# A change to a kernel

A Trainium2 kernel in raw Bass. Each change is traced through the code before it is run; then its result is given, and at the end why.

## The inputs

From the reference program:

~~~python
kernel_name = 'mk_perceiver_d4_seqx_r4_e7b688'
~~~

The reference program's inputs, by name, type and shape:

~~~text
x: float32 [32, 32, 256]
ctx_1024: float32 [32, 257, 256]
mask_BxS2_ff1: float32 [32, 257]
L0_xattn_wq: float32 [256, 256]
L0_xattn_wk: float32 [256, 256]
L0_xattn_wv: float32 [256, 256]
L0_xattn_ln_gamma: float32 [256]
L0_xattn_ln_beta: float32 [256]
L0_xattn_dense_w: float32 [256, 256]
L0_xattn_dense_b: float32 [256]
L0_attn_W_Q: float32 [256, 256]
L0_attn_W_K: float32 [256, 256]
L0_attn_W_V: float32 [256, 256]
L0_attn_W_O: float32 [256, 256]
L0_ffn_scale: float32 [256]
L0_ffn_centroids: float32 [8, 256]
L0_ffn_up_w: float32 [8, 256, 1024]
L0_ffn_down_w: float32 [8, 512, 256]
L1_xattn_ln_g: float32 [256]
L1_xattn_ln_b: float32 [256]
L1_xattn_cln_g: float32 [256]
L1_xattn_cln_b: float32 [256]
L1_xattn_Wq: float32 [256, 1024]
L1_xattn_Wkv: float32 [256, 128]
L1_xattn_Wo: float32 [1024, 256]
L1_xattn_Wff1: float32 [256, 2048]
L1_xattn_Wff2: float32 [1024, 256]
L1_attn_W_attn: float32 [1536, 256]
L1_attn_W_proj: float32 [256, 1024]
L1_ffn_gate_w: float32 [8, 256]
L1_ffn_gate_b: float32 [8]
L1_ffn_w1: float32 [8, 256, 1024]
L1_ffn_b1: float32 [8, 1024]
L1_ffn_w3: float32 [8, 256, 1024]
L1_ffn_b3: float32 [8, 1024]
L1_ffn_w2: float32 [8, 512, 256]
L1_ffn_b2: float32 [8, 256]
L1_ffn_sw1: float32 [256, 1024]
L1_ffn_sb1: float32 [1024]
L1_ffn_sw3: float32 [256, 1024]
L1_ffn_sb3: float32 [1024]
L1_ffn_sw2: float32 [512, 256]
L1_ffn_sb2: float32 [256]
L2_xattn_Wq: float32 [256, 256]
L2_xattn_bq: float32 [256]
L2_xattn_Wk: float32 [256, 256]
L2_xattn_bk: float32 [256]
L2_xattn_Wv: float32 [256, 256]
L2_xattn_bv: float32 [256]
L2_xattn_Wo: float32 [256, 256]
L2_xattn_bo: float32 [256]
L2_attn_w_q: float32 [256, 256]
L2_attn_w_k: float32 [256, 64]
L2_attn_w_v: float32 [256, 64]
L2_attn_w_o: float32 [256, 256]
L2_ffn_gate_w: float32 [8, 256]
L2_ffn_expert_w: float32 [8, 256, 256]
L3_xattn_Wq: float32 [256, 512]
L3_xattn_Wkv: float32 [256, 1024]
L3_xattn_Wout: float32 [512, 256]
L3_xattn_gm: float32 [256]
L3_xattn_bm: float32 [256]
L3_xattn_gl: float32 [256]
L3_xattn_bl: float32 [256]
L3_attn_Wq: float32 [256, 256]
L3_attn_Wk: float32 [256, 256]
L3_attn_Wv: float32 [256, 256]
L3_attn_gq: float32 [16]
L3_attn_gk: float32 [16]
L3_attn_Wo: float32 [256, 256]
L3_attn_bo: float32 [256]
L3_attn_ln_w: float32 [256]
L3_attn_ln_b: float32 [256]
L3_ffn_Wg: float32 [256, 6]
L3_ffn_bg: float32 [6]
L3_ffn_W1: float32 [6, 256, 512]
L3_ffn_b1: float32 [6, 512]
L3_ffn_W2: float32 [6, 512, 256]
L3_ffn_b2: float32 [6, 256]
~~~

## The kernel

This version passes the check below. Parts that the changes do not touch are left out, as marked.

~~~python
from contextlib import ExitStack
import concourse.bass as bass
import numpy as np
from concourse import mybir
F32 = mybir.dt.float32
ALU = mybir.AluOpType
ACT = mybir.ActivationFunctionType
AX = mybir.AxisListType
P = 128
B, S, D = 32, 32, 256
CTX = 257
NT = B * S // P
C = D // P
TB = P // S
# ... lines 15 to 24 left out
        self.X = self.sb("X", [P, NT, D])
# ... lines 26 to 31 left out
        self.before = self.consts[:, 2 * P:2 * P + NT * NT].rearrange("p (a b) -> p a b", b=NT)
# ... lines 33 to 45 left out
        self.PS = es.enter_context(nc.psum_tensor("PS", [P, 8, 512], F32))
# ... lines 47 to 53 left out
        self.norm = Norm(self)
# ... lines 55 to 78 left out
        self.mem, self.at = core.weights[layer % 2], after_slots(layer)
    def take(self, *shape):
        n = 1
        for s in shape:
            n *= s
        out = self.mem[:, self.at:self.at + n]
        self.at += n
        assert self.at <= self.mem.shape[1], self.at
        if len(shape) == 2:
            out = out.rearrange("p (a b) -> p a b", b=shape[1])
        elif len(shape) == 3:
            out = out.rearrange("p (a b c) -> p a b c", b=shape[1], c=shape[2])
        return out
def load_weights(core, sp, layer):
    w, mem = core.dram[f"pack{layer}"], core.weights[layer % 2]
    at = after_slots(layer)
# ... lines 95 to 117 left out
        self.core = core
# ... lines 119 to 165 left out
    def take(self, dve, written, tiles):
        c, nc = self.core, self.core.nc
        if written is not None:
            c.dve_step(dve, written)
        for t in tiles:
            done = nc.vector.bn_stats(c.stats[:, t, :], c.X[:, t, :])
        c.dve_step(dve, done)
        for t in tiles:
            nc.vector.bn_aggr(c.moments[:, t, :], c.stats[:, t, :])
        self.taken = True
# ... lines 176 to 196 left out
        self.core = core
# ... lines 198 to 206 left out
        for half in range(2):
# ... lines 208 to 225 left out
        for half in range(2):
# ... lines 227 to 238 left out
        for half in range(2):
# ... lines 240 to 248 left out
    def ready(self, eng, key, half=1):
# ... lines 250 to 256 left out
    def __init__(self, core, es, name, kind, scale, kv_heads=16):
        self.core, self.name, self.kind, self.scale = core, name, kind, scale
# ... lines 259 to 272 left out
        self.qk_copied, self.v_copied = sem("qk_copied"), sem("v_copied")
# ... lines 274 to 278 left out
        self.probsT_done, self.out_done, self.inverted, self.normed = sem("probsT_done"), sem("out_done"), sem("inverted"), sem("rows_normed")
        self.out_copied, self.proj_done, self.added = sem("out_copied"), sem("proj_done"), sem("added")
    def project(self, pe, xT, xT_v, wqk, wv, tiles):
        nc, PS = self.core.nc, self.core.PS
        for t in tiles:
            if t >= 2:
                pe.wait_ge(self.qk_copied, t - 1)
            for c in range(C):
                last = nc.tensor.matmul(PS[:, 4 + t % 2, 0:self.width], xT[:, c, t * P:(t + 1) * P], wqk[:, c, :], start=(c == 0), stop=(c == 1))
            last.then_inc(self.qk_done, 1)
            if t >= 2:
                pe.wait_ge(self.v_copied, t - 1)
            for c in range(C):
                last = nc.tensor.matmul(PS[:, 6 + t % 2, 0:16 * self.kv_heads], xT_v[:, c, t * P:(t + 1) * P], wv[:, c, :], start=(c == 0), stop=(c == 1))
            last.then_inc(self.v_done, 1)
    def turn_tensor(self, pe, half):
        nc, PS = self.core.nc, self.core.PS
# ... lines 296 to 313 left out
        nc, PS = self.core.nc, self.core.PS
# ... lines 315 to 322 left out
        nc, PS = self.core.nc, self.core.PS
# ... lines 324 to 328 left out
        nc, PS = self.core.nc, self.core.PS
# ... lines 330 to 350 left out
    def values(self, t):
        rows = self.V[:, t, :].rearrange("p (h d) -> p h d", d=16)
        return rows if self.kv_heads == 16 else bcast(rows, 2, 16 // self.kv_heads)
# ... lines 354 to 367 left out
    def out_bank(self, t):
        return self.core.PS[:, 4 + t % 2, 0:16 * 17].rearrange("p (n d) -> p n d", d=17)
    def attend_tensor(self, pe, wo):
        nc, PS, HT = self.core.nc, self.core.PS, self.core.HT
# ... lines 372 to 381 left out
        def weigh(t):
            pe.wait_ge(self.probsT_done, t + 1)
            pe.wait_ge(self.blocks_done, t + 1)
            if self.shared_blocks:
                pe.wait_ge(self.last_block_done, t + 1)
            if t >= 2:
                pe.wait_ge(self.normed, t - 1)
            for n in range(4):
                out = PS[:, 4 + t % 2, 0:16 * 17].rearrange("p (c b e d) -> p c b e d", c=C, b=TB, e=2)[:, n // 2, :, n % 2, :]
                for g in range(4):
                    last = nc.tensor.matmul(out[32 * g:32 * (g + 1)], self.probsT[t % 2][:, 4 * n + g, :],
                                            self.blocks[t % 3][:, 4 * n + g].rearrange("p b d -> p (b d)"), start=True, stop=True)
            last.then_inc(self.out_done, 1)
# ... lines 395 to 415 left out
        nc, PS = self.core.nc, self.core.PS
# ... lines 417 to 485 left out
        nc, PS, X = self.core.nc, self.core.PS, self.core.X
# ... lines 487 to 534 left out
class Rotation:
    def __init__(self, core, es, at, pairs, cos, sin, rows_ready):
        self.core, self.at, self.pairs, self.rows_ready = core, at, pairs, rows_ready
# ... lines 538 to 541 left out
        for k, half in enumerate(self.pairs(self.at.raw[:, t, :])):
# ... lines 543 to 555 left out
    def combine(self, dve, t):
        nc, at = self.core.nc, self.at
# ... lines 558 to 560 left out
        if at.kv_heads == 16:
            first, second = self.pairs(at.QK[:, t, :])
# ... lines 563 to 566 left out
        first, second = self.pairs(at.Q[:, t, :])
        nc.vector.tensor_tensor(first, cosines[:, 0, 0:16], sines[:, 1, 0:16], ALU.subtract)
        nc.vector.tensor_tensor(second, cosines[:, 1, 0:16], sines[:, 0, 0:16], ALU.add)
        first, second = (half.rearrange("p (k r) d -> p k r d", r=each) for half in self.pairs(at.K[:, t, :]))
# ... lines 571 to 576 left out
class Places:
    def __init__(self, core, es, name, experts, choices):
        self.core, self.E, self.K, self.T = core, experts, choices, choices * NT + experts - 1
        E, T = self.E, self.T
        sb = lambda x, shape, dt=F32: es.enter_context(core.nc.sbuf_tensor(f"{name}_{x}", shape, dt))
        self.ones = sb("ones", [P, P])
        self.tile_counts, self.before = sb("tile_counts", [P, NT, E]), sb("before", [P, NT, E])
        self.pairs = sb("pairs", [P, NT, E, NT])
        self.count, self.tiles, self.start = sb("count", [P, E]), sb("tiles", [P, E]), sb("start", [P, E])
# ... lines 586 to 589 left out
        self.counted, self.done = core.sem(f"{name}_counted"), core.sem(f"{name}_weights_placed")
# ... lines 591 to 601 left out
        nc, PS, n = self.core.nc, self.core.PS, NT * self.E
# ... lines 603 to 607 left out
        nc, PS, E = self.core.nc, self.core.PS, self.E
# ... lines 609 to 621 left out
        earlier = self.pairs[:, 1, :, 0:E]
# ... lines 623 to 652 left out
    def mark_columns(self, dve, columns):
# ... lines 654 to 661 left out
        for k in range(K):
            tiles = slice(k * NT, (k + 1) * NT)
# ... lines 664 to 669 left out
        nc, PS, N = self.core.nc, self.core.PS, self.K * NT
# ... lines 671 to 675 left out
        nc, PS, T, K = self.core.nc, self.core.PS, self.T, self.K
# ... lines 677 to 692 left out
class SortedExperts:
    def __init__(self, core, es, name, layer, kind, choices, shared=False):
        self.core, self.name, self.kind, self.layer = core, name, kind, layer
        self.E, self.K, self.S = EXPERTS[layer][0] - shared, choices, NT * shared
# ... lines 697 to 708 left out
        self.hidden, self.side = ring("hidden", [P, 4, P]), ring("side", [P, 4, P])
# ... lines 710 to 723 left out
        self.hidden_done, self.down_done, self.out_copied = sem("hidden_done"), sem("down_done"), sem("out_copied")
# ... lines 725 to 735 left out
        out, at = {}, 0
# ... lines 737 to 748 left out
    def over(self, eng, first, turn, last, steps=0):
# ... lines 750 to 767 left out
    def load(self, sp, rows, rows_done):
        S, T, places, dram = self.S, self.T, self.places, self.core.dram
        up_dram, down_dram = (dram[f"experts{self.layer}_{x}"].rearrange("e p n -> (e p) n") for x in ("up", "down"))
        for half in range(2):
            tiles = slice(4 * half, 4 * half + 4)
# ... lines 773 to 798 left out
        nc, S, T, places = self.core.nc, self.S, self.T, self.places
        at = bass.IndirectOffsetOnAxis
# ... lines 801 to 821 left out
        nc, PS, S, U = self.core.nc, self.core.PS, self.S, self.units
# ... lines 823 to 876 left out
        nc, PS = self.core.nc, self.core.PS
# ... lines 878 to 888 left out
    def scalar(self, act, between=lambda n: None):
        nc, PS, S = self.core.nc, self.core.PS, self.S
# ... lines 891 to 896 left out
        def turn(q, j, shared):
# ... lines 898 to 911 left out
            else:
                for u in range(2):
                    act.wait_ge(self.up_done, 2 * n + (u + 1))
                    at_least(act, (self.gate_done, self.hidden_done)[u], n)
                    for m in range(4):
                        nc.scalar.activation(self.side[u][:, m, :], PS[:, 2 * u, m * P:(m + 1) * P], ACT.Identity,
                                             bias=w["b1"][:, 4 * u + m:4 * u + m + 1]).then_inc(self.side_done, 1)
# ... lines 919 to 925 left out
    def vector(self, dve, between=lambda n: None, final=False):
        nc, PS, X, S, step = self.core.nc, self.core.PS, self.core.X, self.S, self.core.dve_step
# ... lines 928 to 973 left out
        for g in range(NT // 2):
            x, tiles = X[:, 2 * g:2 * g + 2, :], (2 * g, 2 * g + 1)
# ... lines 976 to 995 left out
    nc, PS, n = core.nc, core.PS, wg.shape[2]
# ... lines 997 to 1000 left out
    for half in range(2):
# ... lines 1002 to 1007 left out
def over_batches(eng, first, turn, last, enter=None, leave=None):
# ... lines 1009 to 1023 left out
        self.core = core
# ... lines 1025 to 1114 left out
def l0_cross(core, load_next):
    nc, PS, norm, dve_step, act_step = core.nc, core.PS, core.norm, core.dve_step, core.act_step
    R = 32
    PAIRS = P // R
# ... lines 1119 to 1131 left out
    with ExitStack() as es:
# ... lines 1133 to 1165 left out
        out_done, out_std = core.sem("l0x_out_done"), core.sem("l0x_out_std")
# ... lines 1167 to 1216 left out
        def _(pe):
# ... lines 1218 to 1310 left out
            def bias(bank):
                nc.tensor.matmul(PS[:, bank, :].rearrange("p (t d) -> p t d", d=D), core.ident, bcast(dense_b, 1, 2), start=True, stop=False)
            def project(pair, bank):
                for n in range(2):
                    t = 2 * pair + n
                    for c in range(C):
                        last = nc.tensor.matmul(PS[:, bank, n * D:(n + 1) * D], core.HT[:, c, t * P:(t + 1) * P], dense[:, c, :],
                                                start=False, stop=(n == 1 and c == 1))
                last.then_inc(out_done, 1)
# ... lines 1320 to 1376 left out
        def _(act):
# ... lines 1378 to 1393 left out
            def values(b):
                j = b % 2
                act.wait_ge(scale_ready, b + 1)
                if b >= 3:
                    act.wait_ge(kv_done, b - 2)
                for half in range(2):
                    last = nc.scalar.activation(vr[b % 3][:, half, :, 0:R], PS[:, 2 * j + 1, half * D:(half + 1) * D].rearrange("p (m d) -> p m d", d=R),
                                                ACT.Copy, scale=rstd[j][:, 2 * half + 1:2 * half + 2])
                last.then_inc(v_ready, 1)
# ... lines 1403 to 1484 left out
        def _(dve):
# ... lines 1486 to 1496 left out
            def keep(b):
                dve.wait_ge(kv_done, b + 1)
                A, tmp = PS[:, 4 + b % 2, 0:C * RW].rearrange("p (c r) -> p c r", c=C), kv_tmp[b % 2]
                first = nc.vector.tensor_tensor(tmp[:].rearrange("p c (m d) -> p c m d", d=R), bcast(A[:, :, 0:R], 2, PAIRS),
# ... lines 1501 to 1553 left out
            def add_out(pair, bank):
                both = slice(2 * pair, 2 * pair + 2)
                dve.wait_ge(out_std, pair + 1)
                dve_step(dve, nc.vector.reciprocal(orstd[:, both], ostd[:, both]))
                for n in range(2):
                    t = 2 * pair + n
                    last = nc.vector.scalar_tensor_tensor(core.H[:, t, :], PS[:, bank, n * D:(n + 1) * D], orstd[:, t:t + 1], gamma, ALU.mult, ALU.mult)
                dve_step(dve, last)
                return nc.vector.tensor_tensor(core.X[:, both, :], core.H[:, both, :], core.X[:, both, :], ALU.add)
# ... lines 1563 to 1621 left out
def l0_self(core, load_next):
    nc, norm, flip, dve_step = core.nc, core.norm, core.flip, core.dve_step
    w = core.arena(1)
    wqk, wv, wo = w.take(C, 2 * D), w.take(C, D), w.take(C, D)
    cos, sin, causal, side_of, batch_of = w.take(8), w.take(8), w.take(2 * S), w.take(2), w.take(TB)
    with ExitStack() as es:
        at = SelfAttention(core, es, "l0a", "softmax", 16.0 ** -0.5)
# ... lines 1629 to 1675 left out
def l0_feed_forward(core, load_next):
    nc, PS, norm, flip, dve_step = core.nc, core.PS, core.norm, core.flip, core.dve_step
    E = EXPERTS[2][0]
    w = core.arena(2)
    cent, scale, number = w.take(C, E), w.take(D), w.take(E)
    with ExitStack() as es:
# ... lines 1682 to 1716 left out
        def _(act):
# ... lines 1718 to 1722 left out
            nc.scalar.activation(size[:], size[:], ACT.Sqrt, bias=core.eps6, scale=1.0 / D).then_inc(rooted, 1)
# ... lines 1724 to 1760 left out
def l1_cross(core, load_next):
    nc, PS, norm, flip, dve_step, cn = core.nc, core.PS, core.norm, core.flip, core.dve_step, core.ctx_norm
    HB = 8
    DH = 64
    KEYS = 2 * P
    w = core.arena(3)
    wq, wkv, wo = w.take(C, HB * P), w.take(C, 2 * DH), w.take(HB, D)
    ff1, ff2 = w.take(C, 2 * HB * P), w.take(HB, D)
    ln_g, ln_b, cln_g, cln_b = w.take(C), w.take(C), w.take(C), w.take(C)
    scale = DH ** -0.5
    U = 4
    with ExitStack() as es:
# ... lines 1773 to 1775 left out
        QT = sb("QT", [P, B, HB, S])
        hidden = AT = sb("AT", [P, HB, NT * P])
# ... lines 1778 to 1789 left out
        up_done, side_done, hidden_done, ff_done, ff_added = (sem(n) for n in ("up_done", "side_done", "hidden_done", "ff_done", "ff_added"))
# ... lines 1791 to 1794 left out
        kv_done, kv_scaled, odd_in, v_done, v_copied = sem("kv_done"), sem("kv_scaled"), [sem("odd_in0"), sem("odd_in1")], sem("v_done"), sem("v_copied")
        sim_done, top_done, exps_done, total_done, probs_done = (sem(n) for n in ("sim_done", "top_done", "exps_done", "total_done", "probs_done"))
# ... lines 1797 to 1802 stand in the diff
            load_next(sp)
            for b in range(2):
# ... lines 1805 to 1833 left out
        def _(pe):
# ... lines 1835 to 1843 left out
            for n in range(2 * HB):
# ... lines 1845 to 1853 left out
            for n in range(2 * HB):
                m, half = n // 2, n % 2
                if n == 6:
                    pe.wait_ge(q_copied, 2 * HB)
# ... lines 1858 to 1868 left out
                for g in range(2):
                    for c in range(C):
                        done = nc.tensor.matmul(PS[:, 2 * (n % 2) + g, :], ff1[:, c, (g * HB + m) * P:(g * HB + m + 1) * P],
                                                core.HT[:, c, half * 512:(half + 1) * 512], start=(c == 0), stop=(c == 1))
                done.then_inc(up_done, 1)
            def keys_values(b):
                pe.wait_ge(ctxT_in[b % 2], 16 * (b // 2 + 1))
                if b:
                    pe.wait_ge(v_copied, b)
# ... lines 1878 to 1885 left out
            def sim(b):
                pe.wait_ge(kv_scaled, b + 1)
                pe.wait_ge(odd_in[b % 2], 16 * (b // 2 + 1))
                if b:
                    pe.wait_ge(exps_done, 2 * b)
                for n in range(2):
                    for par, kT in enumerate((kvT[b % 2], kT_odd[b % 2])):
                        rows = slice(DH * par, DH * (par + 1))
                        done = nc.tensor.matmul(PS[:, 2 * n + par, 0:CTX], QT[rows, b, 4 * n:4 * n + 4, :].rearrange("p h q -> p (h q)"), kT[rows, :], start=True, stop=True)
                    done.then_inc(sim_done, 1)
            def flip_probs(b):
                if b:
                    pe.wait_ge(pt_copied_act, b)
                    pe.wait_ge(pt_copied_dve, b)
                for n in range(2):
                    pe.wait_ge(probs_done, 2 * b + n + 1)
                    for half in range(2):
                        for u in (2 * n, 2 * n + 1):
                            done = nc.tensor.transpose(PS[:, 4 + half, u * P:(u + 1) * P], probs[b % 2][:, u, half * P:(half + 1) * P], core.ident[:])
                        if n:
                            done.then_inc(pt_done, 1)
            def weigh(b):
                pe.wait_ge(v_copied, b + 1)
                pe.wait_ge(pt_copied_act, b + 1)
# ... lines 1910 to 1915 stand in the diff
                            u = 2 * n + par
                            done = nc.tensor.matmul(PS[DH * par:DH * (par + 1), 7, n * P:(n + 1) * P], V[b % 3][:, half, :], probsT[b % 2][:, half, u * P:(u + 1) * P],
                                                    start=(half == 0), stop=(half == 1))
# ... lines 1919 to 1936 stand in the diff
                if b + 1 < B:
                    sim(b + 1)
# ... lines 1939 to 1954 stand in the diff
            act.wait_ge(core.weights_in[3], 16)
# ... lines 1956 to 1958 left out
            for n in range(2 * HB):
# ... lines 1960 to 1962 left out
            for n in range(2 * HB):
# ... lines 1964 to 1969 left out
            def exps(b):
                for n in range(2):
                    act.wait_ge(top_done, 2 * b + n + 1)
                    for u in (2 * n, 2 * n + 1):
                        done = nc.scalar.activation(probs[b % 2][:, u, :], PS[:, u, 0:CTX], ACT.Exp, bias=top[b % 2][:, u:u + 1], scale=-1.0,
# ... lines 1975 to 1981 left out
            def copy_out(b):
                act.wait_ge(pv_done, b + 1)
                nc.scalar.activation(AT[:, :, b * S:(b + 1) * S], PS[:, 7, 0:2 * P].rearrange("p (m q) -> p m q", m=HB), ACT.Identity, bias=V_lastT[:, b:b + 1]).then_inc(out_copied, 1)
# ... lines 1985 to 1994 left out
        def _(dve):
# ... lines 1996 to 2002 left out
            def make_hidden(n):
                m, half = n // 2, n % 2
                dve.wait_ge(side_done, n + 1)
                nc.vector.tensor_tensor(hidden[:, m, half * 512:(half + 1) * 512], PS[:, 2 * (n % 2), :], side[n % 2], ALU.mult).then_inc(hidden_done, 1)
# ... lines 2007 to 2013 left out
            def scale_keys_values(b):
                dve.wait_ge(kv_done, b + 1)
                dve.wait_ge(rstd_in[b % 2], 16 * (b // 2 + 1))
                if b >= 2:
                    dve.wait_ge(sim_done, 2 * (b - 1))
                    dve.wait_ge(odd_in[b % 2], 16 * (b // 2))
                nc.vector.tensor_tensor(kvT[b % 2][:], PS[:, 6, 0:CTX], rstd[b % 2][:], ALU.mult).then_inc(kv_scaled, 1)
            def copy_values(b):
# ... lines 2022 to 2026 left out
                nc.vector.tensor_tensor(V[b % 3][:], PS[:, 6, 0:2 * P].rearrange("p (h e) -> p h e", h=2)[:, :, DH:P], bcast(less_V[:, b, :], 1, 2), ALU.add).then_inc(v_copied, 1)
# ... lines 2028 to 2040 left out
            for n in range(4, 2 * HB):
                make_hidden(n)
                if n == 6:
# ... lines 2044 to 2060 stand in the diff
                    tops(b + 1)
                copy_probs(b)
                if b + 1 < B:
                    weights(b + 1, 0)
                if b + 3 < B:
                    scale_keys_values(b + 3)
                if b + 1 < B:
# ... lines 2068 to 2078 stand in the diff
    SETS, DH = 4, 16
    QB = SETS * C
    PAIRS = 2 * NT
    w = core.arena(4)
    wq, wk, wv, wo = w.take(C, SETS * D), w.take(C, D), w.take(C, D), w.take(SETS * C, D)
    causal, quarter_of, batch_of = w.take(4 * S), w.take(4), w.take(TB)
# ... lines 2085 to 2089 left out
    with ExitStack() as es:
# ... lines 2091 to 2095 left out
        blocks = two("blocks", [P, 16, TB, 17])
        scores, probs, probsT = (two(n, [P, 2, 16, S]) for n in ("scores", "probs", "probsT"))
        top, inverse = two("top", [P, 2, 16]), two("inverse", [P, 2, 16])
        rows, OT = two("rows", [P, 2, 16, 16]), two("OT", [P, SETS, C, P])
# ... lines 2100 to 2103 left out
        probsT_done, out_done, inverted, normed, turned = (sem(n) for n in ("probsT_done", "out_done", "inverted", "normed", "turned"))
        proj_done, added = sem("proj_done"), sem("added")
# ... lines 2106 to 2108 left out
        def kind_of(m):
            half, at = divmod(m, BLOCKS)
            return half, ("keys", at) if at < C else ("queries", at - C) if at < C + QB else ("values", 4 * half + 2 * (at - C - QB))
# ... lines 2112 to 2125 left out
        def _(pe):
# ... lines 2127 to 2135 left out
            def project(m):
                half, (what, at) = kind_of(m)
                if m >= BLOCKS:
                    copied(m - 1)
                elif m >= 4:
                    copied(m - 4)
                bank = PS[:, bank_of(m), :]
                if what == "values":
                    for t in (at, at + 1):
                        for c in range(C):
                            done = nc.tensor.matmul(bank[:, (t % 2) * D:(t % 2 + 1) * D], core.HT[:, c, t * P:(t + 1) * P], wv[:, c, :],
                                                    start=(c == 0), stop=(c == 1))
                else:
                    weight = wk if what == "keys" else wq
                    for c in range(C):
                        done = nc.tensor.matmul(bank, weight[:, c, at * P:(at + 1) * P], core.HT[:, c, half * 512:(half + 1) * 512], start=(c == 0), stop=(c == 1))
                done.then_inc(block_done, 1)
            def compare(n):
# ... lines 2154 to 2162 left out
                for i in range(2):
                    for c in range(C):
                        for r in range(2):
                            at = slice(64 * r, 64 * (r + 1))
                            for b in range(TB):
                                done = nc.tensor.matmul(PS[b * S:(b + 1) * S, 2 * (n % 2) + r, i * D + c * P:i * D + (c + 1) * P],
                                                        QT[at, C * (2 * (n % 2) + i) + c, t * P + b * S:t * P + (b + 1) * S],
                                                        K4[at, c, TB * t + b].rearrange("p j k -> p (j k)"), start=True, stop=True)
                done.then_inc(scores_done, 1)
            def weigh(n):
                t = n // 2
                pe.wait_ge(probsT_done, n + 1)
                pe.wait_ge(values_spread, t + 1)
                if n:
                    pe.wait_ge(normed, n)
                else:
                    copied(BLOCKS - 1)
                for i in range(2):
                    for m in range(4):
                        out = PS[:, 4 + i, 0:16 * 17].rearrange("p (c b e d) -> p c b e d", c=C, b=TB, e=2)[:, m // 2, :, m % 2, :]
                        for g in range(4):
                            done = nc.tensor.matmul(out[32 * g:32 * (g + 1)], probsT[n % 2][:, i, 4 * m + g, :],
                                                    blocks[t % 2][:, 4 * m + g].rearrange("p b d -> p (b d)"), start=True, stop=True)
                done.then_inc(out_done, 1)
            def combine(n):
# ... lines 2188 to 2196 left out
                if n % 2:
                    done.then_inc(proj_done, 1)
# ... lines 2199 to 2228 left out
        def _(act):
# ... lines 2230 to 2235 left out
            def spread_values(t):
# ... lines 2237 to 2239 left out
                if t >= 2:
                    act.wait_ge(out_done, 2 * (t - 1))
# ... lines 2242 to 2260 left out
        def _(dve):
# ... lines 2262 to 2281 left out
            def invert(n):
                dve.wait_ge(out_done, n + 1)
# ... lines 2284 to 2289 left out
            def turn_probs(n):
                dve.wait_ge(exps_done, n + 1)
                if n >= 2:
                    dve.wait_ge(out_done, n - 1)
                nc.vector.transpose(probsT[n % 2][:].rearrange("p i h k -> p (i h k)"), probs[n % 2][:].rearrange("p i h k -> p (i h k)")).then_inc(probsT_done, 1)
            def turn_rows(n):
                dve.wait_ge(normed, n + 1)
                if n >= 4 and n % 2 == 0:
                    dve.wait_ge(proj_done, n // 2 - 1)
                nc.vector.transpose(OT[n // 2 % 2][:, 2 * (n % 2):2 * (n % 2) + 2].rearrange("p i c q -> p (i c q)"),
                                    rows[n % 2][:].rearrange("p i h d -> p (i h d)")).then_inc(turned, 1)
            def add(t):
                dve.wait_ge(proj_done, t + 1)
# ... lines 2303 to 2322 left out
def l1_feed_forward(core, load_next):
    nc, PS, norm, flip, dve_step = core.nc, core.PS, core.norm, core.flip, core.dve_step
    E = EXPERTS[5][0] - 1
    w = core.arena(5)
    wg, bg, number = w.take(C, E), w.take(E), w.take(E)
    with ExitStack() as es:
# ... lines 2329 to 2331 left out
        first, second, chosen = sb("first", [P, NT, E]), sb("second", [P, NT, E]), sb("chosen", [P, NT, E])
# ... lines 2333 to 2383 left out
        def _(dve):
# ... lines 2385 to 2401 left out
            nc.vector.tensor_tensor(chosen[:], first[:], second[:], ALU.add).then_inc(chosen_done, 1)
# ... lines 2403 to 2418 left out
def l2_cross(core, load_next):
    nc, PS, norm, flip, dve_step = core.nc, core.PS, core.norm, core.flip, core.dve_step
    w = core.arena(6)
    wq, wk, wv, wo = w.take(C, D), w.take(C, D), w.take(C, D), w.take(C, D)
# ... lines 2423 to 2427 left out
    R = 32
    with ExitStack() as es:
# ... lines 2430 to 2432 left out
        queries, AT = sb("queries", [P, B, C, 2, S]), sb("AT", [P, C, NT * P])
# ... lines 2434 to 2443 left out
        k_done, v_done, k_copied, v_copied = (sem(n) for n in ("k_done", "v_done", "k_copied", "v_copied"))
# ... lines 2445 to 2449 left out
        pv_done, first_half_done, at_done, out_done = (sem(n) for n in ("pv_done", "first_half_done", "at_done", "out_done"))
# ... lines 2451 to 2478 left out
        def _(pe):
# ... lines 2480 to 2510 left out
            def sim(b):
                pe.wait_ge(k_copied, 2 * b + 2)
                if b:
                    pe.wait_ge(exps_done, 2 * b)
                for r in range(U):
                    for c in range(C):
                        rows = slice(R * r, R * (r + 1))
                        last = nc.tensor.matmul(PS[64 * c:64 * (c + 1), r, 0:CTX], queries[rows, b, c, :, :].rearrange("p h q -> p (h q)"),
                                                kT[b % 2][rows, c, :], start=True, stop=True)
                    if r % 2:
                        last.then_inc(sim_done, 1)
            def flip_probs(b):
                pe.wait_ge(probs_done, 2 * b + 2)
                for half in range(2):
                    if half and b + 1 < B:
                        pe.wait_ge(v_copied, b + 2)
                    for u in range(U):
                        last = nc.tensor.transpose(PS[:, 4 + half, u * P:(u + 1) * P], probs[b % 2][:, u, half * P:(half + 1) * P], core.ident[:])
                    last.then_inc(pt_done, 1)
            def weigh(b):
                pe.wait_ge(pt_copied_act, b + 1)
                pe.wait_ge(pt_copied_dve, b + 1)
                if b:
                    pe.wait_ge(at_done, b)
                for c in range(C):
                    for half in range(2):
                        for r in range(U):
                            last = nc.tensor.matmul(PS[R * r:R * (r + 1), 7, c * 64:(c + 1) * 64], V[b % 3][:, half, c * P + R * r:c * P + R * (r + 1)],
                                                    probsT[b % 2][:, half, r, c * 64:(c + 1) * 64], start=(half == 0), stop=(half == 1))
                last.then_inc(pv_done, 1)
# ... lines 2541 to 2558 left out
            for t in range(NT):
# ... lines 2560 to 2562 left out
                if t % 2:
                    done.then_inc(out_done, 1)
            core.keep_busy(0, 4)
        @block.scalar
        def _(act):
# ... lines 2568 to 2573 left out
            for half in range(2):
                act.wait_ge(q_done, half + 1)
                for h in range(2):
                    nc.scalar.activation(queries[:, half * (B // 2):(half + 1) * (B // 2), 0, h, :], PS[:, half, :].rearrange("p (b q) -> p b q", q=S),
                                         ACT.Identity, bias=q_bias[:, 0, h:h + 1], scale=q_scale[:, h:h + 1]).then_inc(q_copied_act, 1)
            def copy_keys(b):
                for n, o in enumerate((1, 0)):
                    act.wait_ge(k_done, 2 * b + n + 1)
                    nc.scalar.activation(kT[b % 2][:, o, :], PS[:, 4 + 2 * o, 0:CTX], ACT.Identity, bias=bk[:, o:o + 1]).then_inc(k_copied, 1)
# ... lines 2583 to 2606 left out
        def _(dve):
# ... lines 2608 to 2619 left out
            def copy_values(b):
# ... lines 2621 to 2625 left out
                nc.vector.tensor_tensor(V[b % 3][:], PS[:, 5, :].rearrange("p (k d) -> p k d", k=2), bcast(V_last[:, b, :], 1, 2), ALU.subtract).then_inc(v_copied, 1)
# ... lines 2627 to 2665 left out
            for n in range(NT // 2):
                x = core.X[:, 2 * n:2 * n + 2, :]
                dve_step(dve, nc.vector.tensor_tensor(x, x, bcast(bo, 1, 2), ALU.add))
                dve.wait_ge(out_done, n + 1)
                written = nc.vector.tensor_tensor(x, PS[:, 4 + n, :].rearrange("p (t d) -> p t d", t=2), x, ALU.add)
                norm.take(dve, written, (2 * n, 2 * n + 1))
def l2_self(core, load_next):
    nc, norm, flip, dve_step = core.nc, core.norm, core.flip, core.dve_step
    w = core.arena(7)
    KV_HEADS = 4
    HEADS = 16 + KV_HEADS
    wqk, wv, wo = w.take(C, HEADS * 16), w.take(C, KV_HEADS * 16), w.take(C, D)
# ... lines 2678 to 2680 left out
        at = SelfAttention(core, es, "l2a", "capped", cap, KV_HEADS)
        at.tanh_scale = 16.0 ** -0.5 / cap
# ... lines 2683 to 2739 left out
def l2_feed_forward(core, load_next):
    nc, PS, norm, flip, dve_step = core.nc, core.PS, core.norm, core.flip, core.dve_step
    E = 8
# ... lines 2743 to 2816 left out
def l3_cross(core, load_next):
    nc, PS, norm, flip, cn = core.nc, core.PS, core.norm, core.flip, core.ctx_norm
    HEADS, DH = 8, 64
    M = HEADS // 2
# ... lines 2821 to 2823 left out
    wq, wkT, wv, wout = w.take(C, M * P), w.take(M, D), w.take(C, M * P), w.take(M, D)
    gm, bm, gl, bl = w.take(C), w.take(C), w.take(C), w.take(C)
    gm_row, bm_row, gl_row, bl_row = w.take(D), w.take(D), w.take(D), w.take(D)
    scale = DH ** 0.5
    with ExitStack() as es:
# ... lines 2829 to 2831 left out
        QT = OT = sb("QT", [P, M, NT * P])
        QW = sb("QW", [P, C, B, HEADS, S])
        hat, tokens = ([QT[:, j, at:at + 2 * D].rearrange("p (h d) -> p h d", h=2) for j in range(2)] for at in (0, 2 * D))
        rest, last_rows, v_bias = sb("rest", [P, B, P]), cn.last, sb("v_bias", [P, M])
# ... lines 2836 to 2848 left out
        sim_done, top_done, exps_done, total_done, probs_done = (sem(n) for n in ("sim_done", "top_done", "exps_done", "total_done", "probs_done"))
        pt_done, pt_copied, rest_copied = sem("pt_done"), sem("pt_copied"), sem("rest_copied")
        pv_done, px_copied, out_done, out_act, out_dve, proj_done = (sem(n) for n in ("pv_done", "px_copied", "out_done", "out_act", "out_dve", "proj_done"))
        last_stored, last_dram = sem("last_stored"), nc.dram_tensor("last_dram", (B, D), F32).ap()
        block = es.enter_context(nc.Block())
        @block.sync
        def _(sp):
            def load_natural(b):
                sp.dma_start(ctx[b % 2][:], core.dram["ctx"][b, 0:2 * P, :].rearrange("(h p) d -> p h d", p=P)).then_inc(ctx_in[b % 2], 16)
            def load_transposed(b):
# ... lines 2859 to 2871 left out
            for f in range(TB):
                for c in range(C):
                    sp.dma_start(rest[DH * c + 1:DH * c + REST, :, :].rearrange("q (t f) d -> q f t d", f=TB)[:, f], core.H[f * S:(f + 1) * S, :, c * P:(c + 1) * P]).then_inc(rest_in, 16)
# ... lines 2875 to 2880 left out
        def _(pe):
# ... lines 2882 to 2884 left out
            for m in range(M):
# ... lines 2886 to 2891 left out
            for n in range(2 * M):
# ... lines 2893 to 2899 left out
            def sim(b):
                pe.wait_ge(keys_done, b + 1)
                pe.wait_ge(latents_placed, b + 1)
                if b >= 2:
                    pe.wait_ge(exps_done, b - 1)
                for u in range(2):
                    for c in range(C):
                        done = nc.tensor.matmul(PS[:, 2 * (b % 2) + u, 0:KEYS], QW[:, c, b, 4 * u:4 * u + 4, :].rearrange("p h q -> p (h q)"), keysT[b % 2][:, c, :],
                                                start=(c == 0), stop=(c == 1))
                done.then_inc(sim_done, 1)
            def flip_probs(b):
                pe.wait_ge(probs_done, 2 * b + 2)
                for half in range(2):
                    for u in range(2):
                        done = nc.tensor.transpose(PS[:, 4, half * 2 * P + u * P:half * 2 * P + (u + 1) * P], probs[b % 2][:, u, half * P:(half + 1) * P], core.ident[:])
                done.then_inc(pt_done, 1)
                for u in range(2):
                    done = nc.tensor.transpose(PS[:, 5, u * P:(u + 1) * P], probs[b % 2][:, u, 2 * P:3 * P], core.ident[:])
                done.then_inc(pt_done, 1)
            def weigh(b):
                pe.wait_ge(pt_copied, b + 1)
                pe.wait_ge(tokens_done, b + 1)
                pe.wait_ge(rest_copied, b + 1)
                if b == 0:
                    pe.wait_ge(rest_in, 16 * 10)
                else:
                    pe.wait_ge(px_copied, b)
                for c in range(C):
                    for half in range(2):
                        nc.tensor.matmul(PS[:, 6 + c, 0:2 * P], tokens[b % 2][:, half, c * P:(c + 1) * P], probsT[b % 2][:, half, :], start=(half == 0), stop=False)
                for c in range(C):
                    half = slice(DH * c, DH * (c + 1))
                    done = nc.tensor.matmul(PS[:, 6 + c, 0:2 * P], rest[half, b, :], probsT_rest[b % 2][half, :], start=False, stop=True)
                done.then_inc(pv_done, 1)
            pe.wait_ge(q_copied, 2 * M)
# ... lines 2935 to 2943 left out
            pe.wait_ge(qw_act, HEADS * C)
# ... lines 2945 to 2974 stand in the diff
            act.wait_ge(core.weights_in[9], 16)
            norm.scalar_twice(act)
            norm.scalar_rows(act, core.X, core.H, normed_done)
            act.wait_ge(v_bias_done, 1)
            nc.scalar.copy(v_bias[:], PS[:, 7, 0:M]).then_inc(v_bias_copied, 1)
            flip.scalar(act, core.HT, gl, bl)
            for n in range(2 * M):
                act.wait_ge(q_done, n + 1)
                nc.scalar.copy(QT[:, n // 2, (n % 2) * 512:(n % 2 + 1) * 512], PS[:, 4 + n % 4, :]).then_inc(q_copied, 1)
            def normalise(b):
# ... lines 2985 to 2987 left out
                for h in range(2):
                    done = nc.scalar.activation(hat[b % 2][:, h, :], ctx[b % 2][:, h, :], ACT.Identity, bias=cn.shift[:, b, h:h + 1], scale=cn.rstd[:, b, h:h + 1])
                done.then_inc(hat_done, 1)
            def exps(b):
# ... lines 2992 to 2994 left out
                for u in range(2):
                    done = nc.scalar.activation(probs[b % 2][:, u, 0:KEYS], PS[:, 2 * (b % 2) + u, 0:KEYS], ACT.Exp, bias=top[b % 2][:, u:u + 1], scale=scale,
# ... lines 2997 to 3008 left out
            def copy_px(b):
                act.wait_ge(pv_done, b + 1)
                nc.scalar.copy(QW[:, :, b, :, :].rearrange("p c h q -> p c (h q)"), PS[:, 6:8, 0:2 * P]).then_inc(px_copied, 1)
# ... lines 3012 to 3020 left out
            for b in range(B):
                copy_probs(b)
                copy_rest(b)
                if b + 2 < B:
# ... lines 3025 to 3033 stand in the diff
            dve.wait_ge(core.x_in, 16)
# ... lines 3035 to 3071 left out
            for b in range(B - 2):
                tops(b + 2)
                if b + 3 < B:
                    shift_keys(b + 3)
                reciprocals(b + 2)
# ... lines 3077 to 3090 stand in the diff
            pool.wait_ge(core.weights_in[9], 16)
            nc.gpsimd.tensor_tensor(last_rows[:], cn.last[:], gm_row[0:B, :], ALU.mult).then_inc(last_done, 1)
# ... lines 3093 to 3099 left out
            pool.wait_ge(q_done, 2 * M)
# ... lines 3101 to 3132 left out
def l3_self(core, load_next):
    nc, norm, flip, dve_step = core.nc, core.norm, core.flip, core.dve_step
    w = core.arena(10)
    wqk, wv, wo = w.take(C, 2 * D), w.take(C, D), w.take(C, D)
    gate = w.take(2, 16)
    bo, ln_w, ln_b, side_of, batch_of = w.take(D), w.take(C), w.take(C), w.take(2), w.take(TB)
    sharp, threshold = 15.0, 0.29514
    with ExitStack() as es:
        at = SelfAttention(core, es, "l3a", "resonance", sharp)
        shift = core.sb("l3a_shift", [P, 1], es)
        at.resonance_bias = shift[:]
# ... lines 3144 to 3157 left out
        def _(pe):
# ... lines 3159 to 3165 left out
            at.attend_tensor(pe, wo)
# ... lines 3167 to 3193 left out
        def _(dve):
# ... lines 3195 to 3201 left out
            for t in range(NT + 2):
# ... lines 3203 to 3211 left out
                if t >= 2:
# ... lines 3213 to 3216 left out
                    dve.wait_ge(at.v_copied, u + 1)
                    nc.vector.tensor_tensor(at.values(u), at.values(u), bcast(gates[:, u, 16:32], 2, 16), ALU.mult).then_inc(gated, 1)
# ... lines 3219 to 3223 left out
def l3_feed_forward(core, load_next):
    nc, PS, norm, flip, dve_step = core.nc, core.PS, core.norm, core.flip, core.dve_step
    E = EXPERTS[11][0]
    w = core.arena(11)
    wg, bg, number = w.take(C, E), w.take(E), w.take(E)
    with ExitStack() as es:
# ... lines 3230 to 3232 left out
        first, second, chosen = sb("first", [P, NT, E]), sb("second", [P, NT, E]), sb("chosen", [P, NT, E])
# ... lines 3234 to 3277 left out
        def _(dve):
# ... lines 3279 to 3289 left out
            nc.vector.tensor_tensor(chosen[:], first[:], second[:], ALU.add).then_inc(chosen_done, 1)
# ... lines 3291 to 3301 left out
def begin(core):
    nc = core.nc
    with nc.Block(no_gpsimd_drain=True) as block:
        @block.sync
        def _(sp):
            for first, last, done in zip(FIRST_PARTS, FIRST_PARTS[1:], (core.weights_in[0], core.vectors_in)):
                sp.dma_start(core.weights[0][:, first:last], core.dram["pack0"][:, first:last]).then_inc(done, 16)
# ... lines 3309 to 3315 left out
        core = Core(nc, es, dram)
# ... lines 3317 to 3424 left out
~~~

## The check

Each version is built for the chip and then run in the instruction-level simulator with its race detector on. The run must end, and the outputs must be finite and agree with the reference within bounds. A version can fail by a data race, a semaphore race, a deadlock, NaN or inf, wrong values, a read of memory that it has not written, or a refusal by the build. The simulator fills memory that was never written with NaN and refuses most reads of bytes that still belong to an earlier tile.

## Change 1, to the kernel above

~~~diff
--- before.py
+++ after.py
@@ -1797,6 +1797,10 @@
         pt_done, pt_copied_act, pt_copied_dve = (sem(n) for n in ("pt_done", "pt_copied_act", "pt_copied_dve"))
         pv_done, out_copied, out_done = sem("pv_done"), sem("out_copied"), sem("out_done")
         block = es.enter_context(nc.Block())
+        def ff_bank(t):
+            return t % 3 if t < NT - 1 else 7
+        def out_bank(t):
+            return (6, 5, 4, 7)[t // 2]
         @block.sync
         def _(sp):
             cn.load(sp, slots)
@@ -1910,6 +1914,8 @@
                 pe.wait_ge(pt_copied_dve, b + 1)
                 if b:
                     pe.wait_ge(out_copied, b)
+                else:
+                    pe.wait_ge(ff_added, NT)
                 for n in range(2):
                     for half in range(2):
                         for par in range(2):
@@ -1919,18 +1925,27 @@
                 done.then_inc(pv_done, 1)
             pe.wait_ge(hidden_done, 2 * HB)
             pe.wait_ge(less_v_done, 1)
-            for t in range(NT):
+            def feed_forward(t):
+                for m in range(HB):
+                    done = nc.tensor.matmul(PS[:, ff_bank(t), 0:D], hidden[:, m, t * P:(t + 1) * P], ff2[:, m, :], start=(m == 0), stop=(m == HB - 1))
+                done.then_inc(ff_done, 1)
+            def project(t):
+                pe.wait_ge(out_copied, TB * t + TB)
+                for m in range(HB):
+                    done = nc.tensor.matmul(PS[:, out_bank(t), (t % 2) * D:(t % 2 + 1) * D], AT[:, m, t * P:(t + 1) * P],
+                                            wo[:, m, :], start=(m == 0), stop=(m == HB - 1))
+                done.then_inc(out_done, 1)
+            for t in range(NT - 1):
                 if t >= 3:
                     pe.wait_ge(ff_added, t - 2)
-                for m in range(HB):
-                    done = nc.tensor.matmul(PS[:, t % 3, 0:D], hidden[:, m, t * P:(t + 1) * P], ff2[:, m, :], start=(m == 0), stop=(m == HB - 1))
-                done.then_inc(ff_done, 1)
+                feed_forward(t)
                 if t in (0, 4):
                     keys_values(t // 4)
                 elif t in (2, 6):
                     flip_values(t // 4)
-            pe.wait_ge(ff_added, NT)
+            pe.wait_ge(ff_added, NT - 1)
             sim(0)
+            feed_forward(NT - 1)
             keys_values(2)
             flip_values(2)
             for b in range(B):
@@ -1939,16 +1954,16 @@
                 flip_probs(b)
                 if b + 3 < B:
                     keys_values(b + 3)
+                if b == B - 2:
+                    pe.wait_ge(v_copied, B)
+                    project(0)
+                elif b == B - 1:
+                    project(1)
                 weigh(b)
                 if b + 3 < B:
                     flip_values(b + 3)
-            pe.wait_ge(out_copied, B)
-            for t in range(NT):
-                for m in range(HB):
-                    done = nc.tensor.matmul(PS[:, 4 + t // 2, (t % 2) * D:(t % 2 + 1) * D], AT[:, m, t * P:(t + 1) * P],
-                                            wo[:, m, :], start=(m == 0), stop=(m == HB - 1))
-                if t % 2:
-                    done.then_inc(out_done, 1)
+            for t in range(2, NT):
+                project(t)
             core.keep_busy(0, 4)
         @block.scalar
         def _(act):
@@ -2044,17 +2059,27 @@
                     dve.wait_ge(last_v_done, 1)
                     nc.vector.tensor_copy(V_lastT[:], PS[:, 6, 0:B]).then_inc(last_v_copied, 1)
                     nc.vector.tensor_copy(less_V_rows[:], PS[0:B, 6, DH:P]).then_inc(less_v_done, 1)
-            for t in range(NT):
+            def add_feed_forward(t):
                 dve.wait_ge(ff_done, t + 1)
-                nc.vector.tensor_tensor(core.X[:, t, :], PS[:, t % 3, 0:D], core.X[:, t, :], ALU.add).then_inc(ff_added, 1)
+                nc.vector.tensor_tensor(core.X[:, t, :], PS[:, ff_bank(t), 0:D], core.X[:, t, :], ALU.add).then_inc(ff_added, 1)
+            def add_out(tiles):
+                first, n = tiles[0], len(tiles)
+                dve.wait_ge(out_done, tiles[-1] + 1)
+                x = core.X[:, first:first + n, :]
+                at = (first % 2) * D
+                written = nc.vector.tensor_tensor(x, PS[:, out_bank(first), at:at + n * D].rearrange("p (t d) -> p t d", t=n), x, ALU.add)
+                norm.take(dve, written, tiles)
+            for t in range(NT - 1):
+                add_feed_forward(t)
                 if t in (1, 5):
                     scale_keys_values(t // 4)
-                elif t in (3, 7):
+                elif t in (3, 6):
                     copy_values(t // 4)
             tops(0)
-            scale_keys_values(2)
             for n in range(2):
                 weights(0, n)
+            add_feed_forward(NT - 1)
+            scale_keys_values(2)
             copy_values(2)
             for b in range(B):
                 if b + 1 < B:
@@ -2068,11 +2093,8 @@
                     weights(b + 1, 1)
                 if b + 3 < B:
                     copy_values(b + 3)
-            for n in range(NT // 2):
-                dve.wait_ge(out_done, n + 1)
-                x = core.X[:, 2 * n:2 * n + 2, :]
-                written = nc.vector.tensor_tensor(x, PS[:, 4 + n, :].rearrange("p (t d) -> p t d", t=2), x, ALU.add)
-                norm.take(dve, written, (2 * n, 2 * n + 1))
+            for tiles in ((0, 1), (2, 3), (4, 5), (6,), (7,)):
+                add_out(tiles)
         cn.loads = B // cn.SLOTS
 def l1_self(core, load_next):
     nc, PS, norm, flip = core.nc, core.PS, core.norm, core.flip
@@ -2945,30 +2967,33 @@
             pe.wait_ge(qw_dve, HEADS * C)
             sim(0)
             sim(1)
-            for b in range(B):
-                flip_probs(b)
-                if b + 2 < B:
-                    sim(b + 2)
-                weigh(b)
-            pe.wait_ge(px_copied, B)
-            for n in range(2 * M):
-                m, half = n // 2, n % 2
+            def values(n):
+                half, m = divmod(n, M)
+                pe.wait_ge(px_copied, (half + 1) * (B // 2))
                 if n >= 2:
-                    pe.wait_ge((out_act, out_dve)[n % 2], n // 2)
+                    pe.wait_ge(*((out_act, n - 1) if n - 2 < M else (out_dve, n - 1 - M)))
                 for par in range(2):
                     for c in range(C):
                         at = (2 * m + par) * DH
                         done = nc.tensor.matmul(PS[DH * par:DH * (par + 1), n % 2, :], wv[:, c, at:at + DH], QW[:, c, half * (B // 2):(half + 1) * (B // 2), 2 * m + par, :],
                                                 start=(c == 0), stop=(c == 1))
                 done.then_inc(out_done, 1)
-            pe.wait_ge(out_act, M)
-            pe.wait_ge(out_dve, M)
+            for b in range(B):
+                flip_probs(b)
+                if b + 2 < B:
+                    sim(b + 2)
+                if b == B - 1:
+                    values(0)
+                weigh(b)
+            for n in range(1, 2 * M):
+                values(n)
             for t in range(NT):
+                if t % 4 == 0:
+                    pe.wait_ge((out_act, out_dve)[t // 4], M)
                 for m in range(M):
                     done = nc.tensor.matmul(PS[:, 4 + t // 2, (t % 2) * D:(t % 2 + 1) * D], OT[:, m, t * P:(t + 1) * P], wout[:, m, :],
                                             start=(m == 0), stop=(m == M - 1))
-                if t % 2:
-                    done.then_inc(proj_done, 1)
+                done.then_inc(proj_done, 1)
             core.keep_busy(0, 4)
         @block.scalar
         def _(act):
@@ -3025,9 +3050,9 @@
                     normalise(b + 2)
                     exps(b + 2)
                 copy_px(b)
-            for n in range(0, 2 * M, 2):
-                act.wait_ge(out_done, n + 1)
-                nc.scalar.activation(OT[:, n // 2, 0:512], PS[:, 0, :], ACT.Identity, bias=v_bias[:, n // 2:n // 2 + 1]).then_inc(out_act, 1)
+            for m in range(M):
+                act.wait_ge(out_done, m + 1)
+                nc.scalar.activation(OT[:, m, 0:512], PS[:, m % 2, :], ACT.Identity, bias=v_bias[:, m:m + 1]).then_inc(out_act, 1)
             norm.load_table(act)
         @block.vector
         def _(dve):
@@ -3077,14 +3102,16 @@
                 if b + 4 < B:
                     scale_keys(b + 4)
             dve.wait_ge(v_bias_copied, 1)
-            for n in range(1, 2 * M, 2):
-                dve.wait_ge(out_done, n + 1)
-                nc.vector.tensor_scalar(OT[:, n // 2, 512:1024], PS[:, 1, :], v_bias[:, n // 2:n // 2 + 1], None, ALU.add).then_inc(out_dve, 1)
-            for n in range(NT // 2):
-                dve.wait_ge(proj_done, n + 1)
-                x = core.X[:, 2 * n:2 * n + 2, :]
-                written = nc.vector.tensor_tensor(x, PS[:, 4 + n, :].rearrange("p (t d) -> p t d", t=2), x, ALU.add)
-                norm.take(dve, written, (2 * n, 2 * n + 1))
+            for m in range(M):
+                dve.wait_ge(out_done, M + m + 1)
+                nc.vector.tensor_scalar(OT[:, m, 512:1024], PS[:, m % 2, :], v_bias[:, m:m + 1], None, ALU.add).then_inc(out_dve, 1)
+            for tiles in ((0, 1), (2, 3), (4, 5), (6,), (7,)):
+                first, n = tiles[0], len(tiles)
+                dve.wait_ge(proj_done, tiles[-1] + 1)
+                x = core.X[:, first:first + n, :]
+                at = (first % 2) * D
+                written = nc.vector.tensor_tensor(x, PS[:, 4 + first // 2, at:at + n * D].rearrange("p (t d) -> p t d", t=n), x, ALU.add)
+                norm.take(dve, written, tiles)
         @block.gpsimd
         def _(pool):
             nc.gpsimd.memset(rest[:], 0.0).then_inc(zeros_set, 1)
~~~

### Trace

1. The hunks in order.
- l1_cross, helpers: `ff_bank(t)` gives banks 0,1,2,0,1,2,0 for t=0..6 and 7 for t=7. `out_bank(t)` gives 6,6,5,5,4,4,7,7.
- `weigh(0)`: new wait `ff_added` >= NT (8).
- PE prologue: feed-forward becomes `feed_forward(t)` for 0..6. Then come `ff_added` >= 7, `sim(0)`, and `feed_forward(7)` in bank 7. New `project(t)` waits `out_copied` >= 4t+4 and increments `out_done` per tile.
- PE main loop: `project(0)` before `weigh(30)` after `v_copied` >= 32, and `project(1)` before `weigh(31)`. Tiles 2..7 come after the loop, and the wait `out_copied` >= B goes away.
- DVE: `add_feed_forward` 0..6 with `copy_values(1)` at t=6. Tile 7 moves after `weights(0, n)`, and `scale_keys_values(2)` after that. `add_out` takes (0,1),(2,3),(4,5),(6,),(7,).
- l3_cross, PE: `values(n)` is half-major in banks 0/1. `values(0)` runs before `weigh(31)`. `proj_done` is incremented per tile, and the `out_act`/`out_dve` waits are split.
- l3_cross, ACT and DVE: ACT takes half 0 for all m and DVE takes half 1. The final adds use the same five groups.

2. Can the new l1 prologue deadlock?
- PE t=0 does ff(0) and keys_values(0). t=2 does ff(2) and flip_values(0). t=3 waits ff_added 1. t=4 waits ff_added 2, does ff(4), and keys_values(1) waits `v_copied` 1.
- DVE gives that v_copied after adding tile 3, whose matmul is already issued.
- t=6 does ff(6) and flip_values(1). DVE scales item 1 at t=5, adds tile 6 and copies values 1, so v_copied=2.
- PE then meets ff_added 7, sim(0), ff(7), and keys_values(2) with v_copied 2.
- DVE: `tops(0)` needs sim_done, `weights(0, n)` follows the ACT exps, tile 7 needs ff_done 8, and scaling 2 needs kv_done 3. All of these are issued by PE without waiting on later DVE work. There is no cycle in the printed lines; the bodies of `tops` and `weights` are left out.

3. Does sim(0) overwrite a feed-forward bank that is still unread? It writes banks 0..3. Tiles 0..6 sat in banks 0..2, and `pe.wait_ge(ff_added, NT - 1)` covers all seven reads. Closed.

4. Is bank 7 free for feed_forward(7), and safe afterwards? `pe.wait_ge(q_copied, 2 * HB)` at n==6 covers ACT's query copies out of it, and `pe.wait_ge(hidden_done, 2 * HB)` before the feed-forward covers DVE's earlier reads. The next writer is weigh(0), which waits `ff_added` >= 8 and so follows the DVE read. `hidden = AT` are the same bytes. `copy_out(0)` writes AT only after pv_done 1, and weigh(0), which raises it, is behind ff(7) and its add. Closed.

5. Does scaling item 2 overwrite kvT[0] too early? It waits `sim_done` >= 2, both of sim(0)'s increments, and odd_in[0] >= 16. Closed.

6. project(0) at b=30 writes bank 6, columns 0:256. The bank's last use is flip_values(31) (after weigh(28)) and copy_values(31) on DVE. `pe.wait_ge(v_copied, B)` is 32, exactly one increment per item, so that read is complete. AT tile 0 needs out_copied 4, far passed. project(1) writes columns 256:512 with out_copied 8. Its `start` clears written bits over the bank but leaves the data of the finished group. DVE reads bank 6 only at out_done 2. Closed.

7. project(2..5) write banks 5 and 4 after weigh(31). These banks held the flipped probabilities of b=31, which ACT and DVE copy out. weigh(31) waits `pt_copied_act` >= 32 and also `pt_copied_dve` >= 32. Closed.

8. project(6) and project(7) write bank 7. Who used bank 7 last? weigh(31) writes `PS[..., 7, n * P:(n + 1) * P]` for n=0,1, columns 0:256. ACT's `copy_out(31)` reads `PS[:, 7, 0:2 * P]` after pv_done 32 and then raises out_copied to 32.
Which out_copied values does PE hold at that point?
- weigh(31): `pe.wait_ge(out_copied, b)` gives 31.
- project(2): 12. project(3): 16. project(4): 20. project(5): 24.
- project(6): TB*6+TB = 28, already satisfied.
project(6) then writes `PS[:, 7, 0:256]`, since 6%2 = 0, with nothing saying copy_out(31) has finished. The old code had `pe.wait_ge(out_copied, B)` before any output matmul and placed these tiles in bank 7 behind it. Only project(7) now waits for 32, and it stands after project(6).
The 32 matmuls of project(2..5) take time, but elapsed time is not an ordering. The DVE waits do not feed PE here either. So a PE write and an ACT read of the same 256 columns of bank 7 are unordered.

9. The last two groups in l1. project(6) raises out_done to 7, and `add_out((6,))` waits `out_done` >= 7 and reads bank 7 columns 0:256. Meanwhile PE goes on to project(7), writing bank 7 columns 256:512 on the same partitions. No semaphore keeps DVE's read apart from these eight matmuls. The Trainium skill's PSUM page says that a TensorE write and a VectorE access to one bank and quadrant at the same time collide even in disjoint columns, and that the guard must be per bank. So this is a second unordered pair on bank 7, by bank rather than by byte.
Earlier groups do not show it: bank 6 is read at out_done 2, bank 5 at 4 and bank 4 at 6, when PE has left each bank.

10. l3 values(0) at b=31 writes bank 0, last used by sim(30). `flip_probs(31)` waits probs_done 64, which lies behind exps(30) and the tops before it. QW for b 0..15 needs px_copied 16, which is waited. Closed.

11. l3 bank reuse. n=2..5 wait out_act 1,2,3,4, and n=6,7 wait out_dve 1,2. Each is the reader of n-2, because ACT reads n=0..3 and DVE reads n=4..7. n=4 waits px_copied 32, so banks 6 and 7 are free before the projection. Closed.

12. l3 aliasing. `OT` shares bytes with hat (columns 0:512) and tokens (512:1024) for j=0,1. ACT writes OT after copy_px(31), behind pv_done 32. DVE writes at out_done 5, behind weigh(31) in PE order. The Trainium skill's TensorE page states that matmuls complete in program order. Projection tiles 0..3 wait out_act 4 and tiles 4..7 wait out_dve 4. Closed.

13. l3 final adds: (6,) waits proj_done 7 and reads bank 7 columns 0:256 while PE writes tile 7 into bank 7. This is the same bank overlap as in step 9, later in the kernel.

14. Ranking. The first fault met is in l1_cross: project(6) enters bank 7 with only out_copied 31 known while copy_out(31) may still read it. It is a same-byte pair that nothing orders, independent of the bank rule. Next come the shared-bank read and write of tiles 6 and 7, in l1 and again in l3. Nothing printed hangs, and no buffer is read unwritten. If copy_out happened to finish in time the values would be right, so the expected report is a race rather than wrong values.

Verdict before the run: it fails with a data race (chance of passing: 7 in 100).

### Result

The version failed with a data race.

~~~text
PsumBankConflict: PSUM bank conflict (core 0): PE WRITE(PS) and the earlier Activation READ(PS) both use PSUM bank 7, partitions 0-31, and nothing orders them: the earlier instruction is Activation instruction #635 and engine PE is only synchronized with Activation instructions through #634.
Prior Instruction I-7560 : ACT Activation wait:S[l1x_pv_done]>=32 out=[dt.float32@l1x_AT_set+992:[[8192, 128], [1024, 8], [1, 32]]] in=[dt.float32@PS_set+3584:[[4096, 128], [1, 256]], dt.float32@l1x_V_lastT_set+31:[[32, 128], [1, 1]], 1, 0] func=ActivationFunctionType.Identity  update:S[l1x_out_copied]++1
Current Instruction I-7064 :  PE Matmult wait:S[l1x_out_copied]>=28 out=[dt.float32@PS_set+3584:[[4096, 128], [1, 256]]] in=[dt.float32@weights1_set+2304:[[10640, 128], [1, 256]], dt.float32@l1x_AT_set+768:[[8192, 128], [1, 128]]] start_tensor_calc=True stop_tensor_calc=False tile_size=(128, 128) tile_position=(0, 0) 
~~~

## Trying a fix

Step 8 found this fault: I-7560 is `copy_out(31)` on Activation and I-7064 is `project(6)`, whose wait is 28; PE holds only 31 from `weigh(31)`. The repair must supply 32 before bank 7 is reused. Steps 9 and 13 name the same bank slip between tiles 6 and 7; both need mending.

~~~diff
--- before.py
+++ after.py
@@ -1931,5 +1931,5 @@
                 done.then_inc(ff_done, 1)
             def project(t):
-                pe.wait_ge(out_copied, TB * t + TB)
+                pe.wait_ge(out_copied, TB * t + TB if t < 6 else B)
                 for m in range(HB):
                     done = nc.tensor.matmul(PS[:, out_bank(t), (t % 2) * D:(t % 2 + 1) * D], AT[:, m, t * P:(t + 1) * P],
@@ -2065,5 +2065,5 @@
             def add_out(tiles):
                 first, n = tiles[0], len(tiles)
-                dve.wait_ge(out_done, tiles[-1] + 1)
+                dve.wait_ge(out_done, tiles[-1] // 2 * 2 + 2)
                 x = core.X[:, first:first + n, :]
                 at = (first % 2) * D
@@ -3108,5 +3108,5 @@
             for tiles in ((0, 1), (2, 3), (4, 5), (6,), (7,)):
                 first, n = tiles[0], len(tiles)
-                dve.wait_ge(proj_done, tiles[-1] + 1)
+                dve.wait_ge(proj_done, tiles[-1] // 2 * 2 + 2)
                 x = core.X[:, first:first + n, :]
                 at = (first % 2) * D
~~~

`project(6)` now follows all 32 copies, while tiles 0 to 5 keep their early waits. The final DVE groups wait for 2, 4, 6, 8 and 8, so PE has left each bank before it is read, in both cross layers. PE issues both tiles without waiting for those adds, so no cycle arises. What remains is a hidden fault resting on left-out bodies such as `keep_busy`, or another overlap later on; that risk looks small. Chance of passing: 86 in 100.

The patched version passed the check.

The run confirms that the three lines together pass the check; it was not run on a chip. The first line cures the reported race. The other two follow the bank rule of steps 9 and 13, but no run tested either alone. They give up the overlap of tile 6's add with tile 7's matmuls, so in both layers the last two groups wait for one count.

## Why change 1 failed

The deciding rule, in the check's own report and in the Trainium skill's PSUM page, is that accesses by two engines to one bank and quadrant need an order. Here both also use the same 256 columns, at `PS_set+3584` in the report, so the write had to follow the read even apart from the bank rule. The removed `pe.wait_ge(out_copied, B)` protected bank 7 before. The new count covers only the AT columns of the tile. On a chip, which was not run, an overlap would raise `PSUM_COLLISION` or corrupt the AT values.

The trace in hindsight. The forecast before the run of change 1 was right, by the true cause: step 8 decided it. Steps 9 and 13 named a second fault, the tile 6 read beside the tile 7 write in bank 7. The patched version keeps that bank and makes the tile 6 read wait for both tiles in `l1_cross` and in `l3_cross`. No printed message shows that second pair, and no run had the first fault mended and this one left, so the reading rests on the code and the bank rule. Steps 2 and 10 rested partly on left-out bodies (`tops`, `weights`, the rest of `exps`). The patched version keeps the order they traced, so its passing run settles their doubts for the simulator.

To carry over. When one wait on a total count is split into per-tile waits, check separately that each count covers the input read and that this count or another wait frees the PSUM bank written. When a group of tiles is read one by one, check that the next tile's matmuls do not use the bank and quadrant being read, or that a wait orders them against the read.
